# A change to a kernel

A Trainium2 kernel in raw Bass. Each change is traced through the code before it is run; then its result is given, and at the end why.

## The inputs

The reference program's inputs, by name, type and shape:

~~~text
x: float32 [6250, 256]
src: int32 [100000]
dst: int32 [100000]
edge_attr_128: float32 [100000, 128]
edge_attr_32: float32 [100000, 32]
edge_weight: float32 [100000]
L0_gnn_Wq: float32 [256, 256]
L0_gnn_bq: float32 [256]
L0_gnn_Wk: float32 [256, 256]
L0_gnn_bk: float32 [256]
L0_gnn_Wv: float32 [256, 256]
L0_gnn_bv: float32 [256]
L0_gnn_Wo: float32 [256, 256]
L0_gnn_bo: float32 [256]
L0_gnn_W1: float32 [256, 512]
L0_gnn_b1: float32 [512]
L0_gnn_W2: float32 [512, 256]
L0_gnn_b2: float32 [256]
L0_gnn_bn1_g: float32 [256]
L0_gnn_bn1_b: float32 [256]
L0_gnn_bn2_g: float32 [256]
L0_gnn_bn2_b: float32 [256]
L1_gnn_W_n2m: float32 [128, 256]
L1_gnn_b_n2m: float32 [128]
L1_gnn_W_r2m: float32 [128, 32]
L1_gnn_b_r2m: float32 [128]
L1_gnn_W_lin1: float32 [128, 128]
L1_gnn_W_lin2: float32 [128, 128]
L1_gnn_b_lin2: float32 [128]
L1_gnn_W_m2n: float32 [256, 128]
L2_gnn_Wn: float32 [256, 256]
L2_gnn_bn: float32 [256]
L2_gnn_We: float32 [256, 128]
L2_gnn_be: float32 [256]
L2_gnn_attn: float32 [1, 1, 256]
L3_gnn_W: float32 [256, 256]
L3_gnn_b: float32 [256]
~~~

## The kernel

This version passes the check below. Parts that the changes do not touch are left out, as marked.

~~~python
from contextlib import ExitStack
import numpy as np
import concourse.bass as bass
from concourse import mybir
F32 = mybir.dt.float32
BF16 = mybir.dt.bfloat16
I32 = mybir.dt.int32
ALU = mybir.AluOpType
ACT = mybir.ActivationFunctionType
AX_X = mybir.AxisListType.X
DVE_ENGINE = mybir.EngineType.DVE
PE_ENGINE = mybir.EngineType.PE
# ... lines 13 to 26 left out
GROUPS = -(-TILES // P)
E_PAD = GROUPS * P * P
G = 8
RING = 4
# ... lines 31 to 62 left out
    at, end = {}, 0
    for name, w in widths:
        at[name] = (end, end + w)
# ... lines 66 to 98 left out
def each(turn, eng, count, body, peeled=0):
    for b in range(peeled):
        body(b, b % turn, True)
    with eng.Fori(peeled // turn, (count - 1) // turn) as i:
        for u in range(turn):
            body(turn * i + u, u, True)
    for b in range((count - 1) // turn * turn, count):
        body(b, b % turn, b < count - 1)
def each_pair(eng, count, body, peeled=0):
    each(2, eng, count, body, peeled)
def build(nc, inp, out):
    top = ExitStack()
    with top:
# ... lines 112 to 130 left out
        banks = top.enter_context(nc.psum_tensor("banks", [P, 8, 512], F32))
# ... lines 132 to 175 left out
        at, at_end = columns(("first_key", STEPS), ("last_key", 1 + STEPS), ("own_key", 2 * BATCHES), ("near", 2 * BATCHES * G))
# ... lines 177 to 205 left out
        with st:
# ... lines 207 to 209 left out
            before = sb(st, "before", [P, GROUPS, NB + 1])
# ... lines 211 to 235 left out
            with nc.Block() as blk:
# ... lines 237 to 239 left out
                def _(dve):
# ... lines 241 to 258 left out
                    step(v.tensor_tensor(before[:, :, :], block_i[:, :].unsqueeze(2).broadcast_to([P, GROUPS, NB + 1]),
                                         block_of.unsqueeze(1).broadcast_to([P, GROUPS, NB + 1]), ALU.is_lt), "before")
# ... lines 261 to 320 left out
                    step(last, "rows")
# ... lines 322 to 370 left out
                def _(pe):
# ... lines 372 to 377 left out
                    pe.wait_ge(idx_dve, at["before"])
                    for g in range(GROUPS):
                        last = nc.tensor.matmul(banks[:, 0, 0:NB + 1], ones[:, :], before[:, g, :], start=(g == 0), stop=(g == GROUPS - 1))
# ... lines 381 to 399 left out
                    pe.wait_ge(idx_dve, at["rows"])
# ... lines 401 to 423 left out
        def first_node_stage():
            st = ExitStack()
            with st:
# ... lines 427 to 432 left out
                wgt, turn = (sb(st, f"n0_{name}", [P, GROUPS, P]) for name in ("wgt", "turn"))
# ... lines 434 to 438 left out
                with nc.Block() as blk:
# ... lines 440 to 463 left out
                    def _(act):
# ... lines 465 to 472 left out
                        for b in range(NB):
                            if b == EARLY - 2:
                                coef_roots(act, EARLY, NB, COEF_STEPS)
                            if b == 40:
                                act.wait_ge(cut_steps, 4)
                                nc.scalar.activation(wgt[:, :, :], turn[:, :, :], ACT.Sin, scale=float(np.pi)).then_inc(sine_done, 1)
# ... lines 479 to 484 left out
                    def _(pe):
# ... lines 486 to 488 left out
                        def turn(b):
# ... lines 490 to 495 left out
                        turn(0)
                        for b in range(NB):
                            u = b % 2
                            if b + 1 < NB:
                                turn(b + 1)
# ... lines 501 to 508 left out
                    def _(dve):
# ... lines 510 to 547 left out
                        def turns_of_edges():
                            dve.wait_ge(wgt_in, 16)
                            v.tensor_scalar(turn[:, :, :], wgt[:, :, :], 0.5 / CUTOFF, None, ALU.mult).then_inc(cut_steps, 1)
                            dve.wait_ge(cut_steps, 1)
                            v.tensor_scalar(wgt[:, :, :], turn[:, :, :], ROUNDER, None, ALU.add).then_inc(cut_steps, 1)
# ... lines 553 to 555 left out
                        def parts_of_turns():
                            dve.wait_ge(cut_steps, 3)
                            v.tensor_tensor(turn[:, :, :], turn[:, :, :], wgt[:, :, :], ALU.subtract).then_inc(cut_steps, 1)
                        def sine_squares():
                            dve.wait_ge(sine_done, 1)
                            v.tensor_tensor(turn[:, :, :], wgt[:, :, :], wgt[:, :, :], ALU.mult).then_inc(cut_steps, 1)
                        def cutoffs():
                            dve.wait_ge(cut_steps, 5)
                            v.tensor_scalar(cut[:, :, :], turn[:, :, :], -1.0, 1.0, ALU.mult, ALU.add).then_inc(cut_steps, 1)
# ... lines 565 to 598 left out
                                reach_of(1)
                            if b == 34:
                                turns_of_edges()
                            if b == 35:
                                whole_turns()
                            if b == 36:
                                parts_of_turns()
                            if b == 41:
                                sine_squares()
                            if b == 42:
                                cutoffs()
                            if b == 43:
                                cutoff_part(0)
                            if b == 44:
                                cutoff_rest(0)
                            if b == 45:
                                cutoff_part(1)
                            if b == 46:
                                cutoff_rest(1)
                            if b == 47:
                                cutoff_part(2)
        def gather_batches(pool, table, width, rows, gathered, summed_tile, picks_read=None):
            def gather(n, u):
                if picks_read and n == RING - 2:
                    pool.wait_ge(picks_read, 1)
                for q in range(G):
                    if not is_step(n, q):
                        continue
                    pool.wait_ge(summed_tile, summed(n - RING, q))
                    at = src_idx[:, n * G + q:n * G + q + 1]
                    nc.gpsimd.indirect_dma_start(out=rows[:, u, q, 0:width], out_offset=None, in_=table,
                                                 in_offset=bass.IndirectOffsetOnAxis(ap=at, axis=0)).then_inc(gathered[u], 16)
            turns(gather)
            for u in range(RING):
                pool.wait_ge(gathered[u], arrived(BATCHES - RING + u, u))
        def arrived(n, u):
            before = range(u, n + 1, RING)
            return 16 * sum(is_step(m, q) for m in before for q in range(G))
        def load_blocks(engine, n):
            return nc.values_load_multi_w_load_instructions(
                batch_row[0:1, bass.ds(n, 1), 0:G].squeeze(1), engines=[engine], min_val=0, max_val=NB - 1,
                skip_runtime_bounds_check_because="clamped when they were made")[1]
        class RowAhead:
            def __init__(self, count):
                self.count = count
                self.read(0)
            def read(self, n):
                if not inside(n):
                    return
                self.blocks = nc.values_load_multi_w_load_instructions(
                    batch_row[0:1, bass.ds(n, 1), 0:self.count].squeeze(1), engines=[DVE_ENGINE], min_val=0, max_val=NB - 1,
                    skip_runtime_bounds_check_because="clamped when they were made")[1]
        def load_ranked(engine, k):
            return nc.values_load_multi_w_load_instructions(
                ranked[0:1, bass.ds(k, 1)], engines=[engine], min_val=0, max_val=NB - 1,
                skip_runtime_bounds_check_because="a block's number")[1][0]
        def load_short(engine, k):
            return nc.values_load_multi_w_load_instructions(
                ranked_full[0:1, bass.ds(k, 1)], engines=[engine], min_val=0, max_val=NB - 2,
                skip_runtime_bounds_check_because="clamped when they were made")[1][0]
        def of_node(ap, b):
            return ap[:, bass.ds(b, 1), :].squeeze(1)
        def summed(j, q):
            return (j + RING) * G + q + 1
# ... lines 663 to 680 stand in the diff
            GH = G * heads
            ring_w = max(row_w, sum_w)
            st = ExitStack()
            with st:
                rows = edge_rows if many else sb(st, f"{tag}_rows", [P, RING, G, ring_w])
                hot = sb(st, f"{tag}_hot", [P, RING, G, P])
                apart = sb(st, f"{tag}_apart", [P, G, P], BF16)
                restart = sb(st, f"{tag}_restart", [GH, 2, FLAGS], BF16)
                maxes = sb(st, f"{tag}_maxes", [GH, P])
                tops = sb(st, f"{tag}_tops", [GH, NEIGHBOURS])
                carry = sb(st, f"{tag}_carry", [GH, 2])
                val = sb(st, f"{tag}_val", [P, GH])
                sums = sb(st, f"{tag}_sums", [P, 3, GH])
                leaky = sb(st, f"{tag}_leaky", [P, RING, 3, GH])
                power = sb(st, f"{tag}_power", [P, 2, GH])
                scale_to = sb(st, f"{tag}_scale_to", [P, heads])
                ends = sb(st, f"{tag}_ends", [P, RING, 2, heads])
                if many:
                    hotT = sb(st, f"{tag}_hotT", [P, G, P], BF16)
                    score_parts = sb(st, f"{tag}_score_parts", [P, NB, PART_W], BF16)
                    node_rows_in = sb(st, f"{tag}_node_rows", [P, 2, G, P], BF16)
                    apartT = sb(st, f"{tag}_apartT", [P, G, P], BF16)
                    at_dst = sb(st, f"{tag}_at_dst", [P, GH])
                else:
                    weight = sb(st, f"{tag}_weight", [P, RING, G])
                    weighted_hot = sb(st, f"{tag}_weighted_hot", [P, 2, G, P])
                node = node_work(st) if node_work else None
                gathered = [sem(f"{tag}_gathered{u}") for u in range(RING)]
                restart_in = [sem(f"{tag}_restart_in{u}") for u in range(2)]
                (apart_ready, hot_ready, val_ready, val_turned, scan_fwd, scan_ready, max_turned, leaky_ready, power_ready, ends_ready, exp_ready,
                 tops_ready, tops_spread, carry_ready, scan_on_ready, weighted, delta_ready, scale_ready, scaled, summed_tile, added, logit_ready) = (sem(f"{tag}_{n}") for n in (
                     "apart_ready", "hot_ready", "val_ready", "val_turned", "scan_fwd", "scan_ready", "max_turned", "leaky_ready",
                     "power_ready", "ends_ready", "exp_ready", "tops_ready", "tops_spread", "carry_ready", "scan_on_ready", "weighted", "delta_ready", "scale_ready", "scaled", "summed_tile", "added", "logit_ready"))
                if many:
                    apartT_ready, hotT_ready, dst_scores, sums_ready, own_ready = (sem(f"{tag}_{n}") for n in (
                        "apartT_ready", "hotT_ready", "dst_scores", "sums_ready", "own_ready"))
                    split_steps, parts_ready = sem(f"{tag}_split_steps"), sem(f"{tag}_parts_ready")
                    cutoff_picked, cutoff_kept = sem(f"{tag}_cutoff_picked"), sem(f"{tag}_cutoff_kept")
                    node_rows_ready = [sem(f"{tag}_node_rows_in{u}") for u in range(2)]
                scan_psum = banks[0:GH, 0, 0:P]
                spread_psum = banks[:, 0, P:P + NEIGHBOURS]
                carry_psum = spread_psum[0:GH, :]
                max_psum = banks[:, 0, MAX_AT:MAX_AT + GH]
                leads = ident[0:GH, :] if many else const_("lead")[0:G * HEADS, :]
                same_head = const_("same_head")[0:GH, :] if many else ones[0:GH, :]
                of_last = const_(f"of_tile{heads}")[0:GH, G - 1:G]
                top_of_tile = const_(f"tops{heads}")[0:GH, :].rearrange("p (d c) -> p d c", d=2)
                with nc.Block() as blk:
                    @blk.gpsimd
                    def _(pool):
                        gather_batches(pool, table, row_w, rows, gathered, summed_tile, cutoff_picked if many else None)
                    @blk.sync
                    def _(sp):
                        def load(n, u):
                            sp.wait_ge(scan_ready, free(n))
                            sp.sem_inc(carriers, 1)
                            flags = restart_line[bass.ds(n * G, G), :].unsqueeze(1).broadcast_to([G, heads, FLAGS])
                            sp.dma_start(restart[:, u, :], flags).then_inc(restart_in[u], 16)
                        def load_rows(n, u):
                            sp.wait_ge(apartT_ready, free(n))
                            sp.sem_inc(carriers, 1)
                            sp.dma_start(node_rows_in[:, u, :, :].rearrange("p q e -> p (q e)"),
                                         node_line[bass.ds(n * SLOTS, SLOTS)].partition_broadcast(P)).then_inc(node_rows_ready[u], 16)
                        def batch(j, r, k=None, last=None):
# ... lines 745 to 769 left out
                    def _(act):
                        if many:
                            act.sem_inc(apartT_ready, 2)
                        def one_hot(n, u):
# ... lines 774 to 779 left out
                            nc.scalar.activation(hot[:, u, :, :], apart[:, :, :], ACT.Relu, bias=ones[:, 0:1], scale=-1.0).then_inc(hot_ready, 1)
# ... lines 781 to 793 left out
                        def exponent(n, u):
                            act.wait_ge(power_ready, n + 1)
                            if many:
                                to = rows[:, u, :, D:D + 2 * HEADS].rearrange("p t (c h) -> p c t h", c=2)
# ... lines 798 to 801 left out
                            else:
# ... lines 803 to 805 left out
                                act.wait_ge(summed_tile, summed(n - 2, G - 1))
                                for q in range(G):
                                    nc.scalar.activation(weighted_hot[:, u % 2, q, :], hot[:, u, q, :], ACT.Copy, scale=weight[:, u, q:q + 1]).then_inc(weighted, 1)
# ... lines 809 to 864 left out
                    def _(pe):
                        pe.sem_inc(summed_tile, RING * G)
                        def dst_side(n, blocks, first, end):
# ... lines 868 to 874 left out
                            for q in range(first, end):
                                last = nc.tensor.matmul(banks[:, 7, q * PART_W:(q + 1) * PART_W], hotT[:, q, :],
                                                        score_parts[:, bass.ds(blocks[q], 1), :].squeeze(1), start=True, stop=True)
# ... lines 878 to 891 left out
                        def delta(n, u):
# ... lines 893 to 896 left out
                            before, first = hot[:, (u - 1) % RING, G - 1, :], hot[:, u, 0, :]
                            nc.tensor.matmul(banks[:, 6, 0:heads], before, ends[:, u, 1, :], start=True, stop=False)
                            nc.tensor.matmul(banks[:, 6, 0:heads], first, ends[:, u, 0, :], start=False, stop=True).then_inc(delta_ready, 1)
                        def sums_of(j, u, q):
                            if many:
                                if q % (G // 2) == 0:
                                    pe.wait_ge(weighted, 2 * j + q // (G // 2) + 1)
                                by = hot[:, u, q, :]
# ... lines 905 to 907 left out
                            sum_tile(pe, j, q, by, rows[:, u, q, 0:sum_w], summed_tile, added, sum_w)
# ... lines 909 to 926 left out
                        def batch(j, r, k=None, last=None):
                            u, un = r, (r + 1) % RING
                            more, still = inside(j + 1), inside(j + 2)
                            blocks = load_blocks(PE_ENGINE, j + 2) if many and still else None
# ... lines 931 to 937 left out
                            if many and still:
                                dst_side(j + 2, blocks, 0, 3)
# ... lines 940 to 945 left out
                            if many and still:
                                dst_side(j + 2, blocks, 3, G)
# ... lines 948 to 966 left out
                    def _(dve):
                        v = nc.vector
                        dve.sem_inc(scan_ready, 2)
                        dve.sem_inc(added, 4)
                        v.memset(tops[:, :], 0.0).then_inc(tops_ready, 1)
                        v.memset(leaky[:, :, :, :], 0.0)
                        v.memset(hot[:, RING - 1, :, :], 0.0)
                        if many:
                            v.memset(rows[:, 0:RING - 2, :, ACC_W - 1:ACC_W], 1.0)
# ... lines 976 to 991 left out
                        def value(n, u):
                            dve.wait_ge(gathered[u], arrived(n, u))
                            if many:
                                dve.wait_ge(logit_ready, n + 1)
                                v.tensor_tensor(val[:, :].rearrange("p (t h) -> p t h", t=G), rows[:, u, :, D:ROW0],
                                                at_dst[:, :].rearrange("p (t h) -> p t h", t=G), ALU.max).then_inc(val_ready, 1)
                            else:
                                v.tensor_tensor(sums[:, 0, :].unsqueeze(2), rows[:, u, :, D + 1:D + 2], edge_q[:, bass.ds(n * G, G)].unsqueeze(2), ALU.add).then_inc(logit_ready, 1)
# ... lines 1000 to 1026 left out
                        def logit(n, u):
                            dve.wait_ge(logit_ready, n + 1)
                            v.tensor_tensor(sums[:, 0, :].rearrange("p (t h) -> p t h", t=G), rows[:, u, :, D:ROW0],
# ... lines 1030 to 1051 left out
                        def weigh(n, u, half):
                            dve.wait_ge(exp_ready, n + 1)
                            to = rows[:, u, half * G // 2:(half + 1) * G // 2, 0:D].rearrange("p t (h c) -> p t h c", h=HEADS)
                            e = banks[:, 1, half * GH // 2:(half + 1) * GH // 2].rearrange("p (t h) -> p t h", t=G // 2)
                            v.tensor_tensor(to, to, e.unsqueeze(3).broadcast_to([P, G // 2, HEADS, HEAD_DIM]), ALU.mult).then_inc(weighted, 1)
                        def rescale(j, block):
                            dve.wait_ge(scale_ready, j + 1)
                            dve.wait_ge(added, j * G + 4)
# ... lines 1060 to 1077 left out
                        if many:
# ... lines 1079 to 1081 left out
                            v.memset(rows[:, RING - 2:RING, :, ACC_W - 1:ACC_W], 1.0)
# ... lines 1083 to 1099 left out
                        def batch(j, r, k=None, last=None):
                            u, un = r, (r + 1) % RING
                            more, still = inside(j + 1), inside(j + 2)
                            blocks = ahead.blocks
                            even = r % 2 == 0
                            if not many:
                                b, b_last = blocks[G], blocks[G + 1]
                            def add(q):
                                add_tile(dve, j, q, blocks[q], summed_tile, added, sum_w)
                            rescale(j, blocks[0])
# ... lines 1110 to 1118 left out
                            if k is not None and even:
                                node.dve_share(dve, k, b, added, j)
# ... lines 1121 to 1135 left out
                                keep_dst(j + 2)
                            if k is not None and not even:
                                node.dve_guess(dve, k)
                            add(4)
                            if still:
                                value(j + 2, (r + 2) % RING)
                            if last is not None and not even:
                                node.dve_row(dve, last, b_last)
                            add(5)
                            if k is not None and not even:
                                node.dve_refine(dve, k, 0)
                            if many and more:
                                weigh(j + 1, un, 0)
                            add(6)
                            if many and more:
                                weigh(j + 1, un, 1)
                            ahead.read(j + 1)
                            if k is not None and not even:
                                node.dve_refine(dve, k, 1)
                            add(7)
                            if still:
                                tile_maxima(j + 2, r % 2)
                        ahead = RowAhead(G if many else ROW_REGS)
                        if many:
                            turns(batch)
                        else:
                            node.dve_start(dve)
                            node_turns(batch)
                        if not many:
                            k, end = IN_LOOP - 1, NB - 1
                            b, b_end = load_ranked(DVE_ENGINE, k), load_ranked(DVE_ENGINE, end)
                            node.dve_share(dve, end, b_end, added, BATCHES)
                            node.dve_refine(dve, k, 2)
                            node.dve_coefs(dve, k)
                            node.dve_add(dve, end, b_end)
                            node.dve_stats(dve, end, b_end)
                            node.dve_aggregate(dve, end)
                            node.dve_guess(dve, end)
                            node.dve_refine(dve, end, 0)
                            node.dve_refine(dve, end, 1)
                            node.dve_row(dve, k, b)
                            node.dve_refine(dve, end, 2)
                            node.dve_coefs(dve, end)
                            node.dve_row(dve, end, b_end)
        def plain_edges(tag, table, width, filtered, node_work):
            st = ExitStack()
            with st:
                rows = sb(st, f"{tag}_rows", [P, RING, G, width])
                hot = sb(st, f"{tag}_hot", [P, 2, G, P])
                if filtered:
                    scaled = sb(st, f"{tag}_scaled", [P, 2, G, RADIAL + 1])
                    edge_in = sb(st, f"{tag}_edge_in", [P, RING, G, EDGE_DIM + RADIAL])
                    scaledT = sb(st, f"{tag}_scaledT", [3 * (RADIAL + 1), 2, 3, P])
                    wr = sb(st, f"{tag}_wr", [3 * (RADIAL + 1), 3 * FILTERS])
                    we = sb(st, f"{tag}_we", [P, 2 * EDGE_DIM])
                    attn = sb(st, f"{tag}_attn", [P, 2, P])
                    be_attn = sb(st, f"{tag}_be_attn", [P, 1])
                    logit_part = sb(st, f"{tag}_logit_part", [P, G, EDGE_DIM])
                gathered = [sem(f"{tag}_gathered{u}") for u in range(RING)]
                hot_ready, summed_tile, added, columns_ready = (sem(f"{tag}_{n}") for n in ("hot_ready", "summed_tile", "added", "columns_ready"))
                if filtered:
                    edge_ready = [sem(f"{tag}_edge_in{u}") for u in range(RING)]
                    (scaled_ready, turned, scaledT_ready, filters, filtered_rows, logits, products, w_in, attn_ready,
                     we_attn_psum, we_attn_ready) = (sem(f"{tag}_{n}") for n in (
# ... lines 1200 to 1206 stand in the diff
                with nc.Block() as blk:
                    @blk.gpsimd
                    def _(pool):
                        gather_batches(pool, table, width, rows, gathered, summed_tile)
                    if not filtered:
                        @blk.sync
                        def _(sp):
                            each_pair(sp, NB, lambda k, u, _: node.sp_store(sp, k))
                            node.sp_end(sp)
                    if filtered:
                        @blk.sync
                        def _(sp):
                            node.sp_start(sp)
                            for to, name in ((wr, "w_r2m"), (we, "we")):
                                sp.dma_start(to[:, :], inp[name]).then_inc(w_in, 16)
                            def load(n, u):
                                tiles = nc.values_load_multi_w_load_instructions(
                                    step_tile[:, bass.ds(n * G, G)], engines=[SP_ENGINE], min_val=0, max_val=TILES - 1,
                                    skip_runtime_bounds_check_because="clamped when they were made")[1]
                                sp.wait_ge(scaled_ready, n + 1)
                                sp.sem_inc(carriers, 1)
                                sp.wait_ge(logits, n + 1)
                                sp.sem_inc(carriers, 1)
                                for q in range(G):
                                    if not is_step(n, q):
                                        continue
                                    sp.dma_start(edge_in[:, u, q, :], inp["edge_attr"][bass.ds(tiles[q] * P, P), :]).then_inc(edge_ready[u], 16)
                            turns(load)
                            for u in range(RING):
                                sp.wait_ge(edge_ready[u], arrived(BATCHES - RING + u, u))
                    @blk.scalar
                    def _(act):
                        if filtered:
                            act.sem_inc(scaledT_ready, 1)
                        def keep_scaledT(n, w):
                            act.wait_ge(turned, n + 1)
                            act.wait_ge(filters, free(n))
                            nc.scalar.copy(scaledT[:, w, :, :], banks[0:3 * (RADIAL + 1), 6, 0:3 * P].rearrange("p (g e) -> p g e", g=3)).then_inc(scaledT_ready, 1)
                        def scale_radial(n, u, w):
                            act.wait_ge(edge_ready[u], arrived(n, u))
                            if later(n, 1):
                                act.wait_ge(turned, n - 1)
                            act.sem_inc(carriers, 1)
                            nc.scalar.copy(scaled[:, w, :, RADIAL:].squeeze(2), cutoff[:, bass.ds(n * G, G)])
                            for q in range(G):
                                last = nc.scalar.activation(scaled[:, w, q, 0:RADIAL], edge_in[:, u, q, EDGE_DIM:], ACT.Copy, scale=cutoff[:, bass.ds(n * G + q, 1)])
                            last.then_inc(scaled_ready, 1)
                        if filtered:
                            act.sem_inc(scaled_ready, RING)
                        if filtered:
                            scale_radial(0, 0, 0)
                            scale_radial(1, 1, 1)
                            keep_scaledT(0, 0)
                            keep_scaledT(1, 1)
                        def batch(j, r, k=None, last=None):
                            if filtered and inside(j + 2):
                                scale_radial(j + 2, (r + 2) % RING, r % 2)
                            if filtered and r % 2 == 0:
                                if k is not None:
                                    node.act_take(act, k, load_ranked(ACT_ENGINE, k), added, j)
                                if last is not None:
                                    node.act_store(act, last)
                                if k is not None:
                                    node.act_keep_sums(act, k)
                                    node.act_bias(act, k)
                            elif filtered and k is not None:
                                node.act_root(act, k)
                                node.act_norm(act, k, load_ranked(ACT_ENGINE, k))
                                node.act_keep(act, k)
                            if filtered and inside(j + 2):
                                keep_scaledT(j + 2, r % 2)
                        if filtered:
                            node.act_start(act)
                            node_turns(batch)
                            node.act_store(act, IN_LOOP - 1)
                            for k in range(IN_LOOP, NB):
                                b = load_ranked(ACT_ENGINE, k)
                                node.act_take(act, k, b, added, BATCHES)
                                node.act_keep_sums(act, k)
                                node.act_bias(act, k)
                                node.act_root(act, k)
                                node.act_norm(act, k, b)
                                node.act_keep(act, k)
                                node.act_store(act, k)
                            node.act_end(act)
                    @blk.tensor
                    def _(pe):
                        pe.sem_inc(summed_tile, RING * G)
                        if filtered:
                            pe.sem_inc(filters, 2)
                            pe.wait_ge(w_in, 32)
                            pe.wait_ge(attn_ready, 1)
                            for c0, c1, rhs in ((0, EDGE_DIM, lambda k: we[:, k * EDGE_DIM:(k + 1) * EDGE_DIM]), (EDGE_DIM, EDGE_DIM + 1, lambda k: col("be", k))):
                                for k in range(2):
                                    last = nc.tensor.matmul(banks[:, 2, c0:c1], attn[:, k, :], rhs(k), start=(k == 0), stop=(k == 1))
                            last.then_inc(we_attn_psum, 1)
                            pe.wait_ge(we_attn_ready, 1)
                        def turn_scaled(n, w):
                            pe.wait_ge(scaled_ready, n + RING + 1)
                            pe.wait_ge(scaledT_ready, n + 1)
                            for g, q in enumerate((0, 3, 5)):
                                last = nc.tensor.transpose(banks[0:3 * (RADIAL + 1), 6, g * P:(g + 1) * P],
                                                           scaled[:, w, q:q + 3, :].rearrange("p q c -> p (q c)"), ident)
                            last.then_inc(turned, 1)
                        def make_filters(n, w):
                            pe.wait_ge(scaledT_ready, n + 2)
                            if later(n):
                                pe.wait_ge(filtered_rows, n)
                            for bank, q0, q1, at in by_bank:
                                g, c = min(q0 // 3, 2), (q0 - (0, 3, 5)[min(q0 // 3, 2)])
                                last = nc.tensor.matmul(banks[:, bank, at * P:(at + q1 - q0) * P], scaledT[:, w, g, :],
                                                        wr[:, c * FILTERS:(c + q1 - q0) * FILTERS], start=True, stop=True)
                            last.then_inc(filters, 1)
                        def sums_of(j, u, q):
                            if q == 0:
                                if filtered:
                                    pe.wait_ge(filtered_rows, j + 1)
                                else:
                                    pe.wait_ge(gathered[u], arrived(j, u))
                                pe.wait_ge(hot_ready, j + 1)
                            sum_tile(pe, j, q, hot[:, u % 2, q, :], rows[:, u, q, :], summed_tile, added, width, sum_banks)
                        if filtered:
                            turn_scaled(0, 0)
                            turn_scaled(1, 1)
                            make_filters(0, 0)
                        def batch(j, u, k=None, last=None):
                            even = filtered and u % 2 == 0
                            odd = filtered and k is not None and u % 2 == 1
                            sums_of(j, u, 0)
                            if even and last is not None:
                                node.pe_product(pe, last)
                            if odd:
                                node.pe_to_node(pe, k)
                            for q in range(1, 4):
                                sums_of(j, u, q)
                            if filtered and inside(j + 1):
                                make_filters(j + 1, (u + 1) % 2)
                            sums_of(j, u, 4)
                            if even and k is not None:
                                node.pe_turn_sums(pe, k)
                            sums_of(j, u, 5)
                            sums_of(j, u, 6)
                            if even and k is not None:
                                node.pe_lin(pe, k)
                            sums_of(j, u, 7)
                            if odd:
                                node.pe_turn(pe, k)
                            if filtered and inside(j + 2):
                                turn_scaled(j + 2, u % 2)
                        if not filtered:
                            turns(batch)
                        else:
                            node.pe_start(pe)
                            node_turns(batch)
                            node.pe_product(pe, IN_LOOP - 1)
                            for k in range(IN_LOOP, NB):
                                node.pe_turn_sums(pe, k)
                                node.pe_lin(pe, k)
                                node.pe_to_node(pe, k)
                                node.pe_turn(pe, k)
                                node.pe_product(pe, k)
                    @blk.vector
                    def _(dve):
                        v = nc.vector
                        dve.sem_inc(added, 4)
                        v.tensor_copy(columns, iota_n).then_inc(columns_ready, 1)
                        dve.wait_ge(columns_ready, 1)
                        if filtered:
                            dve.sem_inc(logits, RING)
                            for k in range(2):
                                last = v.tensor_scalar(attn[:, k, :], ones[:, :], col("attn", k), None, ALU.mult)
                            last.then_inc(attn_ready, 1)
                            dve.wait_ge(we_attn_psum, 1)
                            v.tensor_copy(we_attn, banks[:, 2, 0:EDGE_DIM])
                            v.tensor_copy(be_attn[:, :], banks[:, 2, EDGE_DIM:EDGE_DIM + 1]).then_inc(we_attn_ready, 1)
                            dve.wait_ge(we_attn_ready, 1)
                        def one_hot(n, u):
                            where = dst_loc[:, bass.ds(n * G, G)]
                            v.tensor_tensor(hot[:, u % 2, :, :], columns.unsqueeze(1).broadcast_to([P, G, P]),
                                            where.unsqueeze(2).broadcast_to([P, G, P]), ALU.is_equal).then_inc(hot_ready, 1)
                        def filter_rows(n, u, part):
                            if part == 0:
                                dve.wait_ge(gathered[u], arrived(n, u))
                                dve.wait_ge(filters, ready(n))
                            for bank, q0, q1, at in by_bank[2 * part:2 * part + 2]:
                                to = rows[:, u, q0:q1, :]
                                last = v.tensor_tensor(to, to, banks[:, bank, at * P:(at + q1 - q0) * P].rearrange("p (q f) -> p q f", q=q1 - q0), ALU.mult)
                            if part == 1:
                                last.then_inc(filtered_rows, 1)
                        def logit_products(n, u):
                            dve.wait_ge(edge_ready[u], arrived(n, u))
                            dve.wait_ge(logits, n + RING)
                            v.tensor_tensor(logit_part[:, :, :], edge_in[:, u, :, 0:EDGE_DIM], we_attn.unsqueeze(1).broadcast_to([P, G, EDGE_DIM]), ALU.mult).then_inc(products, 1)
                        def edge_logits(n):
                            dve.wait_ge(products, n + 1)
                            v.tensor_reduce(edge_q[:, bass.ds(n * G, G)], logit_part[:, :, :], AX_X, ALU.add).then_inc(logits, 1)
                        node.dve_start(dve)
                        one_hot(0, 0)
                        if filtered:
                            for n in range(2):
                                logit_products(n, n)
                                edge_logits(n)
                            for part in range(2):
                                filter_rows(0, 0, part)
                        def batch(j, u, k=None, last=None):
                            un, u2 = (u + 1) % RING, (u + 2) % RING
                            blocks = ahead.blocks
                            first, second = k is not None and u % 2 == 0, k is not None and u % 2 == 1
                            b = blocks[G]
                            def add(q):
                                add_tile(dve, j, q, blocks[q], summed_tile, added, width, sum_banks)
                            if filtered and inside(j + 2):
                                logit_products(j + 2, u2)
                            add(0)
                            if filtered and inside(j + 2):
                                edge_logits(j + 2)
                            if first and not filtered:
                                node.dve_scale(dve, k, b, added, j)
                            add(1)
                            if filtered and second:
                                node.dve_add(dve, k, b)
                            if inside(j + 1):
                                one_hot(j + 1, un)
                            ahead.read(j + 1)
                            add(2)
                            if filtered and second:
                                node.dve_stats(dve, k, b)
                            if filtered and last is not None and u % 2 == 0:
                                node.dve_row(dve, last)
                            if filtered and inside(j + 1):
                                filter_rows(j + 1, un, 0)
                            add(3)
                            if filtered and second:
                                node.dve_aggregate(dve, k)
                            if filtered and inside(j + 1):
                                filter_rows(j + 1, un, 1)
                            if first and not filtered:
                                node.dve_add(dve, k, b)
                            add(4)
                            add(5)
                            if filtered and second:
                                node.dve_coefs(dve, k)
                            add(6)
                            add(7)
                        ahead = RowAhead(ROW_REGS)
                        node_turns(batch)
                        if filtered:
                            node.dve_row(dve, IN_LOOP - 1)
                            for k in range(IN_LOOP, NB):
                                b = load_ranked(DVE_ENGINE, k)
                                node.dve_add(dve, k, b)
                                node.dve_stats(dve, k, b)
                                node.dve_aggregate(dve, k)
                                node.dve_coefs(dve, k)
                                node.dve_row(dve, k)
                        else:
                            for k in range(IN_LOOP, NB):
                                b = load_ranked(DVE_ENGINE, k)
                                node.dve_scale(dve, k, b, added, BATCHES)
                                node.dve_add(dve, k, b)
                        if filtered:
                            dve.wait_ge(logits, BATCHES + RING)
                            v.tensor_scalar(edge_q[:, 0:BATCHES * G], edge_q[:, 0:BATCHES * G], be_attn[:, 0:1], None, ALU.add)
        def column_stats(dve, RT, part, i, width, last, done):
            dve.wait_ge(done, ready(i))
            for f in range(2):
                nc.vector.bn_stats(part[:, f, bass.ds(i, 1), :].squeeze(1), RT[:, f, bass.ds(i * width, last if isinstance(i, int) else width)])
        def column_norm(dve, part, count, whole, scaling, gamma, beta, steps, root_ready):
            v = nc.vector
            n = 0
            def link(ins):
                nonlocal n
                n += 1
                ins.then_inc(steps, 1)
                dve.wait_ge(steps, n)
            link(v.memset(scaling[:, :, :], 0.0))
            for f in range(2):
                last = v.bn_aggr(whole[:, f, :], part[:, f, 0:count, :].rearrange("p i s -> p (i s)"))
            link(last)
# ... lines 1486 to 1494 left out
        def layer0_tail():
            st = ExitStack()
            with st:
# ... lines 1498 to 1501 left out
                weights = [sb(st, name, [P, width]) for name, width in (("wo", 2 * D), ("w1", 2 * FF), ("w2", 4 * D))]
# ... lines 1503 to 1507 left out
        def attention_out(RT, part, whole, scaling, weights, weights_in):
            st = ExitStack()
            with st:
# ... lines 1511 to 1525 left out
                with nc.Block() as blk:
# ... lines 1527 to 1560 left out
                    def _(pe):
# ... lines 1562 to 1564 left out
                        def turn(b, u):
# ... lines 1566 to 1570 left out
                        def block(b, u, more):
                            if more:
                                turn(b + 1, 1 - u)
# ... lines 1574 to 1582 left out
                        turn(0, 0)
# ... lines 1584 to 1699 left out
        def add_and_filter(RT, scaling, w, w_in):
            st = ExitStack()
            with st:
# ... lines 1703 to 1715 left out
                with nc.Block() as blk:
# ... lines 1717 to 1758 left out
                    def _(pe):
                        def turn(b):
# ... lines 1761 to 1786 left out
                        for s in range(NB + SET + 4):
# ... lines 1788 to 1791 left out
                            if s < NB:
                                turn(s)
# ... lines 1794 to 1847 left out
        class GcnNode:
# ... lines 1849 to 1854 left out
            def dve_scale(self, dve, k, b, added, j):
                dve.wait_ge(added, steps_before(j) + 4)
# ... lines 1857 to 1872 left out
        class GatNode:
# ... lines 1874 to 1897 left out
            def dve_share(self, dve, k, b, added, j):
                dve.wait_ge(added, steps_before(j) + 4)
# ... lines 1900 to 1927 left out
            def dve_refine(self, dve, k, turn):
                v, n = nc.vector, self.norm
                root = self.bits[:, 1:2].bitcast(F32) if turn == 0 else n[:, 4:5]
                done = STEPS2 * k + 5 + 3 * turn
# ... lines 1932 to 1936 left out
                v.tensor_tensor(n[:, 6:7] if turn == REFINES - 1 else n[:, 4:5], root, n[:, 5:6], ALU.mult).then_inc(self.steps, 1)
# ... lines 1938 to 1979 left out
        class FilterNode:
# ... lines 1981 to 2025 left out
            def act_take(self, act, k, b, added, j):
                act.wait_ge(added, steps_before(j) + 4)
# ... lines 2028 to 2125 left out
        to, at = (whole, CONST[name]) if name in CONST else (at_first, PREP[name])
# ... lines 2127 to 2149 left out
def kernel(**inputs):
# ... lines 2151 to 2154 left out
    def padded(array, rows, value=0):
        fill = np.full((rows - array.shape[0],) + array.shape[1:], value, array.dtype)
# ... lines 2157 to 2199 left out
~~~

## The check

Each version is built for the chip and then run in the instruction-level simulator with its race detector on. The run must end, and the outputs must be finite and agree with the reference within bounds. A version can fail by a data race, a semaphore race, a deadlock, NaN or inf, wrong values, a read of memory that it has not written, or a refusal by the build. The simulator fills memory that was never written with NaN and refuses most reads of bytes that still belong to an earlier tile.

## Change 1, to the kernel above

~~~diff
--- before.py
+++ after.py
@@ -663,18 +663,22 @@
         def sum_tile(pe, j, q, onehot, rows, summed_tile, added, width, turn=4):
             if not is_step(j, q):
                 return
-            pe.wait_ge(added, j * G + bank_free(q, turn))
-            nc.tensor.matmul(banks[:, 2 + q % turn, 0:width], onehot, rows, start=True, stop=True).then_inc(summed_tile, 1)
-        def bank_free(q, turn):
+            pe.wait_ge(added, bank_free(j, q, turn))
+            nc.tensor.matmul(banks[:, sum_bank(j, q, turn), 0:width], onehot, rows, start=True, stop=True).then_inc(summed_tile, 1)
+        def sum_bank(j, q, turn):
+            return (j * G + q) % turn if turn > 4 else 2 + q % turn
+        def bank_free(j, q, turn):
+            if turn > 4:
+                return max(j * G + q - turn, -1) + 5
             before = q - turn if q >= turn else max(e for e in range(G) if e % turn == q) - G
-            return before + 5
+            return j * G + before + 5
         def add_tile(dve, j, q, block, summed_tile, added, width, turn=4):
             if not is_step(j, q):
                 return
             dve.wait_ge(summed_tile, summed(j, q))
             dve.wait_ge(added, j * G + q + 4)
             at = acc[:, bass.ds(block, 1), 0:width].squeeze(1)
-            nc.vector.tensor_tensor(at, at, banks[:, 2 + q % turn, 0:width], ALU.add).then_inc(added, 1)
+            nc.vector.tensor_tensor(at, at, banks[:, sum_bank(j, q, turn), 0:width], ALU.add).then_inc(added, 1)
         def softmax_edges(tag, table, row_w, sum_w, heads, node_work=None):
             many = heads > 1
             slope = ATT0_SLOPE if many else ATT2_SLOPE
@@ -1200,7 +1204,7 @@
                          "scaled_ready", "turned", "scaledT_ready", "filters", "filtered_rows", "logits", "products", "w_in",
                          "attn_ready", "we_attn_psum", "we_attn_ready"))
                     by_bank = ((0, 0, 3, 0), (1, 3, 6, 0), (0, 6, 7, 3), (1, 7, 8, 3))
-                sum_banks = 3 if filtered else 4
+                sum_banks = 3 if filtered else 6
                 columns = banks[:, 5, 0:P] if filtered else banks[:, 6, 0:P]
                 we_attn = banks[:, 5, P:P + EDGE_DIM]
                 node = node_work(st, logit_part) if filtered else node_work(st)
~~~

### Trace

1. The hunks, in order.
   - `sum_tile` waits on `added` for `bank_free(j, q, turn)` and writes `banks[:, sum_bank(j, q, turn), 0:width]`.
   - `sum_bank` is new: `(j * G + q) % turn` when `turn > 4`, else `2 + q % turn`.
   - `bank_free` takes `j`. For `turn > 4` it gives `max(j * G + q - turn, -1) + 5`; otherwise it returns the old sum with `j * G` moved inside.
   - `add_tile` reads the bank that `sum_bank` names.
   - `sum_banks` in `plain_edges` goes from 4 to 6 when `filtered` is false, so the unfiltered pass uses banks 0 to 5 instead of 2 to 5.

2. Callers with `turn` of 3 or 4. `softmax_edges` calls `sum_tile` and `add_tile` without `turn`, so it gets 4; the filtered pass gives 3. For turn 4, q = 1: `before` = 5 - 8 = -3, the wait is 8j + 2, the bank is 3. The old expression was `j * G + bank_free(q, turn)`, also 8j - 3 + 5. For turn 3, q = 7: `before` = 4, the wait is 8j + 9, bank 2 + 1 = 3. Both are unchanged. Only the unfiltered pass differs.

3. Is `j` a Python integer where `%` and `max` are applied? `each` has a `Fori` form whose index would be symbolic. The unfiltered PE `sums_of` calls `arrived(j, u)`, which runs `range(u, n + 1, RING)`; that accepts only an integer. PE's `turns(batch)` therefore gives integers. On the vector side, the softmax pass runs its batch through `node_turns`, and that batch calls `value(j + 2, ...)`, which calls `arrived` too, so `node_turns` also gives integers. `turns` itself is in a part left out, but these two uses decide it. `sum_bank` then folds to a constant bank.

4. The wait values, with n = 8j + q. The vector engine starts with `dve.sem_inc(added, 4)`, and each `add_tile` adds 1, so after the add of step m, `added` is m + 5.
   - n = 0 to 5: max(n - 6, -1) = -1, wait 4, met by the starting increment. Banks 0 to 5, each taken for the first time.
   - n = 6 (j = 0, q = 6): wait 0 + 5 = 5, the add of step 0 done; bank 0, which held step 0.
   - n = 8 (j = 1, q = 0): wait 7, the add of step 2 done; bank 8 % 6 = 2, which held step 2.
   - n = 45 (j = 5, q = 5): wait 44, the add of step 39 done; bank 3, and 39 % 6 = 3.
   - Last steps: the same formula. A q outside `is_step` is skipped on both engines by the same test. `add_tile` already needs `added` to reach `j * G + q + 4` exactly, so the count has no hole before a real step.

   The write after read on each bank is closed by `pe.wait_ge(added, bank_free(j, q, turn))`.

5. The reading side. `add_tile` waits `summed(j, q)` = (j + 4)·8 + q + 1 = 32 + n + 1. PE starts with `pe.sem_inc(summed_tile, RING * G)`, 32, and each matmul adds 1 at its own completion. At n = 8 the wait is 41, reached when the ninth matmul ends, and the bank read is 2, the bank that matmul wrote. Writer and reader share `sum_bank`, so no step reads another step's sum.

6. Can PE and the vector engine meet in one bank? The Trainium skill's page on PSUM says that two engines in one bank and quadrant at once raise a collision. While the vector engine reads step m in bank m % 6, `added` is at most m + 4. PE may then write steps up to m + 5, since step m + 6 needs m + 5. Steps m + 1 to m + 5 lie in the five other banks. Step m + 6 waits for exactly this add to end.

7. The other tenants of banks 0 to 5 in the unfiltered pass. `columns` is `banks[:, 6, 0:P]` there, so `one_hot` reads bank 6 and stays clear. `we_attn` names bank 5, but its write and its reads stand under `if filtered`. `by_bank` uses banks 0 and 1 only in `make_filters` and `filter_rows`, both called only when filtered. Bank 2 as a target for `attn` and bank 6 for `scaled` are filtered as well. On ScalarE, the setup, `batch` body and tail calls are all guarded by `filtered`; the sync engine only runs `sp_store` and `sp_end`. The body of `GcnNode.dve_scale` and `dve_add` is left out, so PSUM scratch there cannot be excluded; no printed line shows any.

8. Does a deeper PE lead break some buffer whose safety came from four banks?
   - `hot` has two slots, and `one_hot(j + 1, un)` carries no wait of its own. It follows `add(1)` in the vector queue, and `add(0)` of batch j has waited for `summed(j, 0)`. PE completes matmuls in order, so all of batch j - 1, the last reader of that slot, is done.
   - PE running into batch j + 1 waits `hot_ready` of j + 2, which that `one_hot` raises when it ends.
   - `rows` is refilled after `summed(n - RING, q)`, which follows PE reads and not banks; a step further ahead still waits `gathered[u]`.

   These orders do not use the bank count.

9. Deadlock. PE at n needs the add of n - 6, which needs matmul n - 6, earlier in PE's queue. In batch j the vector engine reaches `one_hot(j + 1, un)` after adds 0 and 1, which need matmuls of batch j only. The new wait for n at least 6 asks for less than the old n - 4 + 5. For n = 0 to 2 it asks for 4 instead of 1, 2 and 3, but `sem_inc(added, 4)` stands at the head of the vector block, before any wait. No cycle forms.

10. Operands. Each matmul output is `width` columns in one bank, as before. The add has one PSUM input and one SBUF input, which is legal. `start=True, stop=True` on each matmul clears and overwrites, so old contents of banks 0 and 1 do not enter. Banks 0 and 1 were used by earlier stages in their own `nc.Block()`; the lines between the stages are left out. Another caller of the two-argument `bank_free` is not visible either; the one printed call is updated.

11. Weighing. The riskiest new access is PE's write to banks 0 and 1, newly in the sum ring. Reuse is closed by `max(j * G + q - turn, -1) + 5`, and the printed unfiltered path has no other user of these banks. What remains is the unprinted body of `GcnNode`. The forecast is that the version passes.

Verdict before the run: it passes the check (chance of passing: 88 in 100).

### Result

The version passed the check. It also gave the right result on a Trainium2 chip.

## Why change 1 passed

A near version failed with a data race:

~~~text
PsumBankConflict: PSUM bank conflict (core 0): DVE READ(banks) and the earlier PE WRITE(banks) both use PSUM bank 2, partitions 0-31, and nothing orders them: the earlier instruction is PE instruction #3641 and engine DVE is only synchronized with PE instructions through #3638.
Prior Instruction I-51804 :  PE Matmult wait:S[e1_added]>=4 out=[dt.float32@banks_set+1408:[[4096, 128], [1, 128]]] in=[dt.float32@e1_rows_set+384:[[4096, 128], [1, 128]], dt.float32@e1_hot_set+384:[[2048, 128], [1, 128]]] start_tensor_calc=True stop_tensor_calc=True tile_size=(128, 128) tile_position=(0, 0)  update:S[e1_summed_tile]++1
[cut]
~~~

From that version to this one (the hunks that bear on the fault; 2 others are left out):

~~~diff
--- before.py
+++ after.py
@@ -664,14 +664,13 @@
             if not is_step(j, q):
                 return
-            pe.wait_ge(added, max(4, j * G + bank_free(q, turn)))
-            nc.tensor.matmul(sum_area(q, width, turn), onehot, rows, start=True, stop=True).then_inc(summed_tile, 1)
-        def sum_area(q, width, turn):
-            if turn < G:
-                return banks[:, 2 + q % turn, 0:width]
-            a_bank = 512 // width
-            return banks[:, 2 + q // a_bank, q % a_bank * width:(q % a_bank + 1) * width]
-        def bank_free(q, turn):
+            pe.wait_ge(added, bank_free(j, q, turn))
+            nc.tensor.matmul(banks[:, sum_bank(j, q, turn), 0:width], onehot, rows, start=True, stop=True).then_inc(summed_tile, 1)
+        def sum_bank(j, q, turn):
+            return (j * G + q) % turn if turn > 4 else 2 + q % turn
+        def bank_free(j, q, turn):
+            if turn > 4:
+                return max(j * G + q - turn, -1) + 5
             before = q - turn if q >= turn else max(e for e in range(G) if e % turn == q) - G
-            return before + 5
+            return j * G + before + 5
         def add_tile(dve, j, q, block, summed_tile, added, width, turn=4):
             if not is_step(j, q):
@@ -680,5 +679,5 @@
             dve.wait_ge(added, j * G + q + 4)
             at = acc[:, bass.ds(block, 1), 0:width].squeeze(1)
-            nc.vector.tensor_tensor(at, at, sum_area(q, width, turn), ALU.add).then_inc(added, 1)
+            nc.vector.tensor_tensor(at, at, banks[:, sum_bank(j, q, turn), 0:width], ALU.add).then_inc(added, 1)
         def softmax_edges(tag, table, row_w, sum_w, heads, node_work=None):
             many = heads > 1
@@ -1206,5 +1205,5 @@
                          "attn_ready", "we_attn_psum", "we_attn_ready"))
                     by_bank = ((0, 0, 3, 0), (1, 3, 6, 0), (0, 6, 7, 3), (1, 7, 8, 3))
-                sum_turn = G
+                sum_banks = 3 if filtered else 6
                 columns = banks[:, 5, 0:P] if filtered else banks[:, 6, 0:P]
                 we_attn = banks[:, 5, P:P + EDGE_DIM]
~~~

The easiest break is between the vector engine reading one sum and PE writing a later one. In the unfiltered pass `max(j * G + q - turn, -1) + 5` holds PE. While step m is being added, `added` is at most m + 4, so PE may write up to step m + 5. `(j * G + q) % turn` puts those five steps in the five other banks, and step m + 6 needs m + 5.

The near version guarded column areas, not banks. `sum_turn = G` gave turn 8, and `sum_area` packed `512 // width` sums into a bank. The write in the message starts at 1408 = 2·512 + 384, so with width 128 it is q = 3 in bank 2. Its wait is max(4, 0 + 3 - 8 + 5) = 4, met by the starting increment. The read is likely the add of q = 0: its `summed_tile` wait covers that matmul only, and #3638 to #3641 is three matmuls. The columns are disjoint, but the bank is the same.

The rule is the message's, and the Trainium skill's PSUM page agrees: order two engines by bank and quadrant, not by address. That page reports the hardware error for disjoint columns too; no chip run of the near version is shown.

The trace in hindsight. The forecast was right. Step 6 decided it: five later steps in five other banks, and step m + 6 waiting for the add. Recounted, step 4's waits 4, 5, 7 and 44, step 5's 41 and step 9's old waits 1, 2 and 3 all hold. 

Steps 7 and 10 left doubts over the unprinted `GcnNode` bodies and the lines between stages, and step 3 left `turns` unseen. The passing run settles that no conflict or stale sum arose there in the simulator, and the chip gave the right result.

To carry over. When a ring of PSUM results grows or packs several results into one bank, check that every write PE may issue during a vector read falls in another bank or quadrant, since disjoint columns of one bank and quadrant still conflict.
